# A change to a kernel

A Trainium2 kernel in raw Bass. Each change is traced through the code before it is run; then its result is given, and at the end why.

## The inputs

From the reference program:

~~~python
kernel_name = 'mk_macaron_d1_jaxref_r8_c31123'
_drawn_inputs = setup_inputs
def setup_inputs(seed: int=0):
    np.random.seed(seed)
    _w = jnp.asarray
    def _L0_attn_setup():
        import jax, jax.numpy as jnp
        import numpy as np
        HIDDEN = 128
        HEADS = 16
        HEAD_DIM = HIDDEN // HEADS
        key = jax.random.key(seed)
        ks = jax.random.split(key, 9)
        s = 1.0 / np.sqrt(HIDDEN)
        def lin(kw, kb):
            W = jax.random.uniform(kw, (HIDDEN, HIDDEN), jnp.float32, -s, s)
            b = jax.random.uniform(kb, (HIDDEN,), jnp.float32, -s, s)
            return (W, b)
        Wq, bq = lin(ks[0], ks[1])
        Wk, bk = lin(ks[2], ks[3])
        Wv, bv = lin(ks[4], ks[5])
        Wo, bo = lin(ks[6], ks[7])
        x = jax.random.normal(ks[8], (2, 256, HIDDEN), jnp.float32)
        return {'x': x, 'Wq': Wq, 'bq': bq, 'Wk': Wk, 'bk': bk, 'Wv': Wv, 'bv': bv, 'Wo': Wo, 'bo': bo}
    _L0_attn_in = _L0_attn_setup()
    def _L0_ffn_setup():
        import jax, jax.numpy as jnp
        import numpy as np
        K = 2
        key = jax.random.key(seed)
        ks = jax.random.split(key, 7)
        B, S, D, E = (2, 256, 128, 8)
        H = 4 * D
        sd = 1.0 / np.sqrt(D)
        sh = 1.0 / np.sqrt(H)
        return {'x': jax.random.normal(ks[0], (B, S, D), jnp.float32), 'Wr': jax.random.normal(ks[1], (D, E), jnp.float32) * sd, 'br': jax.random.normal(ks[2], (E,), jnp.float32) * sd, 'W1': jax.random.normal(ks[3], (E, D, H), jnp.float32) * sd, 'b1': jax.random.normal(ks[4], (E, H), jnp.float32) * sd, 'W2': jax.random.normal(ks[5], (E, H, D), jnp.float32) * sh, 'b2': jax.random.normal(ks[6], (E, D), jnp.float32) * sh}
    _L0_ffn_in = _L0_ffn_setup()
    _d = {'L0_attn_x': _L0_attn_in['x'], 'L0_attn_Wq': _L0_attn_in['Wq'], 'L0_attn_bq': _L0_attn_in['bq'], 'L0_attn_Wk': _L0_attn_in['Wk'], 'L0_attn_bk': _L0_attn_in['bk'], 'L0_attn_Wv': _L0_attn_in['Wv'], 'L0_attn_bv': _L0_attn_in['bv'], 'L0_attn_Wo': _L0_attn_in['Wo'], 'L0_attn_bo': _L0_attn_in['bo'], 'L0_ffn_Wr': _L0_ffn_in['Wr'], 'L0_ffn_br': _L0_ffn_in['br'], 'L0_ffn_W1': _L0_ffn_in['W1'], 'L0_ffn_b1': _L0_ffn_in['b1'], 'L0_ffn_W2': _L0_ffn_in['W2'], 'L0_ffn_b2': _L0_ffn_in['b2']}
    _x0 = _d['L0_attn_x']
    _d['L0_attn_x'] = jax.random.normal(jax.random.fold_in(jax.random.key(seed), 1), (8, 512, 128), dtype=_x0.dtype)
    del _x0
    return _d
def setup_inputs(seed=0):
    import zlib
    import numpy as np
    out = dict(_drawn_inputs(seed))
    spreads = {}
    factors = {'L0_attn_Wq': 2.751, 'L0_attn_bq': 8.0, 'L0_attn_Wk': 2.67, 'L0_attn_bk': 8.0}
    for name, (base, spread) in spreads.items():
        noise = np.random.default_rng([zlib.crc32(name.encode()), seed]).standard_normal(out[name].shape)
        drawn = base * np.exp(spread * noise) if base else spread * noise
        out[name] = jnp.asarray(drawn.astype(out[name].dtype))
    for name, factor in factors.items():
        out[name] = (out[name] * factor).astype(out[name].dtype)
    return out
~~~

## The kernel

This version passes the check below. Parts that the changes do not touch are left out, as marked.

~~~python
from contextlib import ExitStack
import concourse.bass as bass
from concourse import mybir
F32 = mybir.dt.float32
BF16 = mybir.dt.bfloat16
I32 = mybir.dt.int32
ALU = mybir.AluOpType
ACT = mybir.ActivationFunctionType
AX = mybir.AxisListType
P = 128
F32R = mybir.dt.float32r
BANK = 512
TOKENS = 8 * 512
TT = TOKENS // P
NB = 8
S = 512
BT = S // P
HEADS = 16
HD = 8
G = 4
J = HEADS // G
D = 128
E = 8
H = 512
HC = H // P
TOPK = 2
NT = TOPK * TOKENS // P + E - 1
MAXT = TOKENS // P
EPS = 1e-5
B1_AT, B2_AT, W2_AT = H, H + HC, H + HC + D
WROW = W2_AT + HC * D
AHEAD = 4
LAG = 6
HOTS = 4
CHUNKS = 4
CT = TT // CHUNKS
SEQS = 2
PARTS = 4 * HD
SHIFT = PARTS
DEN = HD
SPARE = {(0, 0): "turn_max", (0, 1): "turn_acc", (0, 2): "q", (0, 3): "k",
# ... lines 42 to 44 left out
BEFORE = ("turn_attn", "project")
NEXT = ("q", "k", "v")
STATISTICS = ((1, 1), (1, 3), (2, 1), (2, 3))
def build(nc, x_in, wr_in, br_in, experts, wqkv_in, wo_in, bqk_in, bvo_in, out):
    with ExitStack() as ctx:
        def sb(name, shape, dt=F32):
            return ctx.enter_context(nc.sbuf_tensor(name, shape, dt))
        def sem(name):
            return ctx.enter_context(nc.semaphore(name))
        psum = ctx.enter_context(nc.psum_tensor("psum", [P, 8, BANK], F32))
        xn_rows = nc.dram_tensor("xn_rows", [TOKENS, D], F32).ap()
        y_rows = nc.dram_tensor("y_rows", [TOPK * TOKENS + NT * P, D], F32).ap()
# ... lines 57 to 62 left out
        weight = sb("weight", [P, TOPK, TT])
# ... lines 64 to 66 left out
        wr = sb("wr", [D, E])
        br = sb("br", [P, E])
        before = sb("before", [P, P], BF16)
        ones_bf = sb("ones_bf", [P, P], BF16)
        e_rev = sb("e_rev", [P, TT, E])
        tile_steps = sb("tile_steps", [P, E, MAXT])
        tile_no = sb("tile_no", [P, NT, E])
        restart = sb("restart", [P, E, TT])
        ones_e = sb("ones_e", [P, E])
        lane = sb("lane", [P, P])
        block_no = sb("block_no", [P, NT])
        row_no = sb("row_no", [P, TOPK, TT])
        unused_no = sb("unused_no", [P, NT])
        w_all = sb("w_all", [P, E, WROW])
        wqkv = sb("wqkv", [D, 3, D])
        wo = sb("wo", [D, D])
        bqk = sb("bqk", [P, 2])
        bvo = sb("bvo", [P, 2, D])
        qk_rows = nc.dram_tensor("qk_rows", [2, 2, P, S], F32).ap()
        max_rows = nc.dram_tensor("max_rows", [2, J, S], F32).ap()
        qx = sb("qx", [P, G, J, S], F32R)
        kx = sb("kx", [P, G, J, S], F32R)
        with ExitStack() as ffn_only:
            def sb_ffn(name, shape, dt=F32):
                return ffn_only.enter_context(nc.sbuf_tensor(name, shape, dt))
# ... lines 92 to 105 left out
            ends = sb_ffn("ends", [P, E])
            base = sb_ffn("base", [P, E])
            where = sb_ffn("where", [P, TT, E])
            where_j = sb_ffn("where_j", [P, TT, E])
            slot_f = sb_ffn("slot_f", [P, TOPK, TT])
            slot = sb_ffn("slot", [P, TOPK, TT], I32)
            lane_int = sb_ffn("lane_int", [P, TOPK, TT], I32)
            block_int = sb_ffn("block_int", [P, TOPK, TT], I32)
            slot_lane = sb_ffn("slot_lane", [P, TOPK, TT])
            slot_block = sb_ffn("slot_block", [P, TOPK, TT])
            past = sb_ffn("past", [P, NT, E])
            expert_f = sb_ffn("expert_f", [P, NT])
            expert = sb_ffn("expert", [P, NT], I32)
            in_lane = sb_ffn("in_lane", [P, HOTS, TOPK, P])
            in_block = sb_ffn("in_block", [P, HOTS, TOPK, NT])
            unused = sb_ffn("unused", [P, NT])
            row_f = sb_ffn("row_f", [P, NT])
            row_of = sb_ffn("row_of", [P, NT], I32)
            token = sb_ffn("token", [P, NT], I32)
            w_up = sb_ffn("w_up", [P, AHEAD, W2_AT])
            xs = sb_ffn("xs", [P, AHEAD, D])
            xsT = sb_ffn("xsT", [P, 2, P])
            hT = sb_ffn("hT", [P, 2, HC, P])
            ys = sb_ffn("ys", [P, AHEAD, D])
# ... lines 130 to 183 left out
        dve_step = sem("dve_step")
# ... lines 185 to 189 left out
        xnT_sb = sem("xnT_sb")
        routed_ps = sem("routed_ps")
        gap_ready = sem("gap_ready")
        gap_exp = sem("gap_exp")
        picked_ready = sem("picked_ready")
        counts_ps = sem("counts_ps")
        slots_ready = sem("slots_ready")
        pool_hot = sem("pool_hot")
        dve_hot = sem("dve_hot")
        slot_map_ps = sem("slot_map_ps")
        tokens_ready = sem("tokens_ready")
        w_up_sb = sem("w_up_sb")
        xs_in = [sem(f"xs_in{i}") for i in range(AHEAD)]
        xsT_ps = sem("xsT_ps")
        xsT_sb = sem("xsT_sb")
        h_ps = sem("h_ps")
        h_act = sem("h_act")
        h_dve = sem("h_dve")
        y_ps = sem("y_ps")
# ... lines 209 to 217 left out
        stored = sem("stored")
        ps_st = [psum[:, 2 * i:2 * i + 2, :] for i in range(2)]
        ps_s = [psum[:, 4 + i, :] for i in range(2)]
        ps_acc = psum[:, 6, :]
        ps_spare = psum[:, 7, :]
        ps_t = [psum[:, 6 + i, :] for i in range(2)]
        ps_slot_map = psum[:, 2, 0:NT]
        ps_h = [[psum[:, 2 * i + c // 2, c % 2 * P:(c % 2 + 1) * P] for c in range(HC)] for i in range(2)]
        ps_y = [psum[:, 4 + i, 0:D] for i in range(2)]
        ps_score = psum[:, 5, 0:TT * E].rearrange("p (t e) -> p t e", e=E)
        ps_rank = psum[:, 0, 0:TT * E].rearrange("p (t e) -> p t e", e=E)
        ps_total = psum[:, 1, 0:TT * E].rearrange("p (t e) -> p t e", e=E)
        xn_rows_v = xn_rows.rearrange("(t p) d -> p t d", p=P)
        y_rows_v = y_rows[0:TOPK * TOKENS].rearrange("(j b t p) d -> b p t j d", p=P, j=TOPK, t=BT)
        x_v = x_in.rearrange("(t p) d -> p t d", p=P)
        out_v = out.rearrange("(t p) d -> p t d", p=P)
        PHASES = 2
        QKX = 16 * 5
        def one(i):
            return bass.ds(i, 1)
        def wait(eng, semaphore, count):
            if not isinstance(count, int) or count > 0:
                eng.wait_ge(semaphore, count)
        def wait_alone(eng, semaphore, count, carrier=sp_waited):
            if not isinstance(count, int) or count > 0:
                eng.wait_ge(semaphore, count)
                eng.sem_inc(carrier, 1)
# ... lines 245 to 250 left out
        def tasks(g, c, first, after):
# ... lines 252 to 258 left out
            return what
        def done(n):
            return n + 3
        def tile_of(p, i, k):
            return p * NT + 4 * i + k, (p * NT + k) % 2
        def uses_of(p, k):
            return p * ((NT + AHEAD - 1 - k) // AHEAD)
# ... lines 266 to 275 left out
        def _(pool):
            n = [0]
            def step(ins):
                ins.then_inc(pool_step, 1)
                n[0] += 1
                pool.wait_ge(pool_step, n[0])
# ... lines 282 to 292 left out
            step(nc.gpsimd.iota(e_rev[:], [[0, TT], [-1, E]], base=E, channel_multiplier=0,
                                allow_small_or_imprecise_dtypes=True))
            step(nc.gpsimd.iota(tile_steps[:], [[0, E], [P, MAXT]], base=0, channel_multiplier=0,
                                allow_small_or_imprecise_dtypes=True))
            nc.gpsimd.iota(tile_no[:], [[1, NT], [0, E]], base=0, channel_multiplier=0,
                           allow_small_or_imprecise_dtypes=True).then_inc(pool_step, 1)
            n[0] += 1
            pool.wait_ge(pool_step, n[0])
            step(nc.gpsimd.iota(lane[:], [[1, P]], base=0, channel_multiplier=0, allow_small_or_imprecise_dtypes=True))
            step(nc.gpsimd.iota(block_no[:], [[1, NT]], base=0, channel_multiplier=0,
                                allow_small_or_imprecise_dtypes=True))
            step(nc.gpsimd.iota(unused_no[:], [[P, NT]], base=1 + TOPK * TOKENS, channel_multiplier=1,
                                allow_small_or_imprecise_dtypes=True))
            nc.gpsimd.iota(row_no[:], [[TOKENS, TOPK], [P, TT]], base=1, channel_multiplier=1,
                           allow_small_or_imprecise_dtypes=True).then_inc(consts, 1)
            def attention_consts():
                step(nc.gpsimd.memset(qx[:].bitcast(F32), 0.0))
                step(nc.gpsimd.memset(kx[:].bitcast(F32), 0.0))
                nc.gpsimd.memset(kx[SHIFT:SHIFT + 2].bitcast(F32), 1.0).then_inc(at_consts, 1)
                pool.wait_ge(at_consts, 1)
# ... lines 313 to 316 left out
            def add_bo(b):
                wait_alone(pool, xb_ready, b + 1, pool_waited)
                nc.gpsimd.tensor_tensor(x[:, bass.ds(4 * b, BT), :], x[:, bass.ds(4 * b, BT), :],
                                        bvo[:, 1:2, :].to_broadcast([P, BT, D]), ALU.add).then_inc(bo_added, 1)
            def combine(b):
                wait_alone(pool, rows_in[0], 16 * TOPK * (b + 1), pool_waited)
                for j in range(TOPK):
                    part = rows[:, 0, :, j, :]
                    nc.gpsimd.tensor_tensor(part, part, weight[:, j, bass.ds(BT * b, BT)].unsqueeze(2).to_broadcast([P, BT, D]),
                                            ALU.mult).then_inc(seq_weighted[j], 1)
                seq = x[:, bass.ds(BT * b, BT), :]
                wait_alone(pool, seq_weighted[0], b + 1, pool_waited)
                nc.gpsimd.tensor_tensor(seq, seq, rows[:, 0, :, 0, :], ALU.add).then_inc(seq_first, 1)
                wait_alone(pool, seq_weighted[1], b + 1, pool_waited)
                wait_alone(pool, seq_first, b + 1, pool_waited)
                nc.gpsimd.tensor_tensor(seq, seq, rows[:, 0, :, 1, :], ALU.add).then_inc(seq_combined, 1)
                wait_alone(pool, seq_combined, b + 1, pool_waited)
            def norm(b):
                pool.wait_ge(var_ready, CHUNKS + b + 1)
                nc.gpsimd.tensor_tensor(rstd[:, 0:BT], var_eps[:, 0:BT], neg_half[:, 0:BT], ALU.pow).then_inc(rstd_ready, 1)
                wait_alone(pool, rstd_ready, CHUNKS + b + 1, pool_waited)
                wait_alone(pool, xbT_ps, b, pool_waited)
                nc.gpsimd.tensor_tensor(xb[:], x[:, bass.ds(BT * b, BT), :], meanvar[:, 0:BT, 0:1].to_broadcast([P, BT, D]),
                                        ALU.subtract).then_inc(centered, 1)
                pool.wait_ge(centered, b + 1)
                nc.gpsimd.tensor_tensor(xb[:], xb[:], rstd[:, 0:BT].unsqueeze(2).to_broadcast([P, BT, D]), ALU.mult).then_inc(xb_ready, 1)
            def attention():
                combine(0)
                norm(0)
                step(nc.gpsimd.memset(vx[:], 0.0))
                step(nc.gpsimd.memset(vx[:, :, :, DEN:DEN + 1], 1.0))
                add_bo(0)
                combine(1)
                norm(1)
                for g in range(G):
                    expand_v(0, g)
                def run(b, first, after):
                    if after:
                        add_bo(b + 1)
                    if not first:
                        expand_v(b, G - 1)
                    if after == 2:
                        combine(b + 2)
                    if after:
                        expand_v(b + 1, 0)
                        expand_v(b + 1, 1)
                    if after == 2:
                        norm(b + 2)
                    if after:
                        expand_v(b + 1, 2)
                sequences(pool, run)
# ... lines 368 to 400 left out
        def _(sp):
# ... lines 402 to 440 left out
            def scattered(p):
                for k in range(AHEAD):
                    sp.wait_ge(y_out[k], 16 * uses_of(p + 1, k))
            def load_results(b, at=0):
                for j in range(TOPK):
                    sp.dma_start(rows[:, at, :, j, :], y_rows_v[one(b), :, :, j, :].rearrange("b p t d -> p (b t) d")).then_inc(rows_in[at], 16)
            def attention():
                scattered(0)
                load_results(0)
                wait_alone(sp, seq_combined, 1)
                load_results(1)
                store_qk(0, 0)
                store_qk(0, 1)
                for g in range(G - 1):
                    expand_qk(0, g)
                place_max(0, 0)
                def run(b, first, after):
                    expand_qk(b, G - 1)
                    if after == 2:
                        wait_alone(sp, seq_combined, b + 2)
                        load_results(b + 2)
                    place_max(b, 1)
                    if after:
                        store_qk(b + 1, 0)
                        store_qk(b + 1, 1)
                        expand_qk(b + 1, 0)
                    place_max(b, 2)
                    if after:
                        expand_qk(b + 1, 1)
                    place_max(b, 3)
                    if after:
                        expand_qk(b + 1, 2)
                        place_max(b + 1, 0)
                sequences(sp, run)
# ... lines 475 to 490 left out
            sp.wait_ge(stored, 16 * NB)
        @block.scalar
        def _(act):
            def front(p):
                for q in range(TT // 4):
                    g = p * (TT // 4) + q
                    act.wait_ge(xnT_ps, g + 1)
                    act.wait_ge(routed_ps, done(g - 2))
                    nc.scalar.activation(xnT[:, q % 2, :], ps_t[q % 2], ACT.Copy).then_inc(xnT_sb, 1)
                act.wait_ge(gap_ready, p + 1)
                nc.scalar.activation(gap[:], gap[:], ACT.Exp).then_inc(gap_exp, 1)
            def fetch(p, i, k):
                n, _ = tile_of(p, i, k)
                e = act.value_load(expert[0:1, one(4 * i + k)], min_val=0, max_val=E - 1)
                wait(act, y_sb, done(n - AHEAD))
                nc.scalar.activation(w_up[:, k % AHEAD, :], w_all[:, one(e), 0:W2_AT], ACT.Copy).then_inc(w_up_sb, 1)
            def hidden(p, i, k):
                n, b = tile_of(p, i, k)
                act.wait_ge(h_ps, done(n))
                act.wait_ge(w_up_sb, done(n))
                act.wait_ge(y_ps, done(n - 2))
                for c in range(HC // 2):
                    last = nc.scalar.activation(hT[:, b, c, :], ps_h[b][c], ACT.Relu,
                                                bias=w_up[:, k % AHEAD, B1_AT + c:B1_AT + c + 1])
                last.then_inc(h_act, 1)
            def turn_x_out(b):
                act.wait_ge(xbT_ps, b + 1)
                wait(act, v_ps, b)
                nc.scalar.activation(xbT[:], ps_spare, ACT.Copy).then_inc(xbT_sb, 1)
            def high(b, which):
                act.wait_ge(qk_ps, 2 * b + which + 1)
                wait(act, qk_stored[which], 16 * b)
                parts = (q_parts, k_parts)[which]
                nc.scalar.activation(parts[:, 0, :], ps_spare, ACT.Identity, bias=bqk[:, which:which + 1]).then_inc(qk_high, 1)
            def turn_attn_out(b):
                act.wait_ge(attn_turned, b + 1)
                wait(act, o_ps, b)
                nc.scalar.activation(attnT[:], ps_spare, ACT.Copy).then_inc(attnT_sb, 1)
            def max_high_part(b, g):
                u = 4 * b + g
                act.wait_ge(maxT_ps, u + 1)
                wait(act, max_stored, 16 * u)
                nc.scalar.activation(max_parts[:, 0, :], ps_spare[0:J, :], ACT.Copy).then_inc(max_high, 1)
            def exps(b, g, c, half):
                step = 16 * b + 4 * g + c
                act.wait_ge(st_ps, 2 * step + half + 1)
                wait(act, pv_ps, step - 1)
                nc.scalar.activation(probs[:, c % 2, 2 * half:2 * half + 2, :], ps_st[half], ACT.Exp,
                                     scale=HD ** -0.5).then_inc(exp_sb, 1)
            def acc_done(b, g):
                u = 4 * b + g
                act.wait_ge(pv_ps, 4 * u + 4)
                wait(act, acc_turned, u - 1)
                nc.scalar.activation(acc_sb[:, g % 2, :], ps_acc, ACT.Copy).then_inc(acc_out, 1)
            def attention():
                turn_x_out(0)
                high(0, 0)
                high(0, 1)
                turn_x_out(1)
                max_high_part(0, 0)
                def run(b, first, after):
                    for g in range(G):
                        for c in range(BT):
                            what = tasks(g, c - 1, first, after) if c else tasks(g - 1, BT - 1, first, after)
                            if what == "turn_max":
                                at = (4 * g + c - 1) // 4 + 1
                                max_high_part(b + at // G, at % G)
                            elif what == "turn_x":
                                turn_x_out(b + 2)
                            elif what == "q":
                                high(b + 1, 0)
                            elif what == "k":
                                high(b + 1, 1)
                            elif what == "turn_attn":
                                turn_attn_out(b - 1)
                            exps(b, g, c, 0)
                            exps(b, g, c, 1)
                            if c == 0 and not (first and g == 0):
                                acc_done(b - (g == 0), (g - 1) % G)
                sequences(act, run)
                acc_done(NB - 1, G - 1)
                turn_attn_out(NB - 1)
            for s in (xnT_sb, h_act, w_up_sb):
                act.sem_inc(s, 2)
            for p in range(PHASES):
                if p == 1:
                    attention()
                front(p)
                act.wait_ge(slots_ready, p + 1)
                if p == 0:
                    act.wait_ge(experts_in, 16 * E)
                fetch(p, 0, 0)
                fetch(p, 0, 1)
                hidden(p, 0, 0)
                def step(i, k, up1, up2):
                    if up2:
                        fetch(p, i, k + 2)
                    if up1:
                        hidden(p, i, k + 1)
                tiles(act, step)
        @block.tensor
        def _(pe):
# ... lines 593 to 595 left out
            def front(p):
                first = p * (TT // 4)
                for q in range(TT // 4 + 1):
                    if q < TT // 4:
                        pe.wait_ge(xn_ready, first + q + 1)
                        pe.wait_ge(xnT_sb, done(first + q - 2))
                        for j in range(4):
                            mm = nc.tensor.transpose(ps_t[q % 2][:, j * P:(j + 1) * P], xn[:, 4 * q + j, :], ident[:])
                        mm.then_inc(xnT_ps, 1)
                    if q:
                        pe.wait_ge(xnT_sb, done(first + q - 1))
                        for j in range(4):
                            mm = nc.tensor.matmul(ps_score[:, 4 * (q - 1) + j, :], xnT[:, (q - 1) % 2, j * P:(j + 1) * P], wr[:],
                                                  start=True, stop=True)
                        mm.then_inc(routed_ps, 1)
                pe.wait_ge(picked_ready, p + 1)
                rhs = picked[:].rearrange("p t e -> p (t e)")
                nc.tensor.matmul(psum[:, 0, 0:TT * E], before[:], rhs, start=True, stop=True)
                nc.tensor.matmul(psum[:, 1, 0:TT * E], ones_bf[:], rhs, start=True, stop=True).then_inc(counts_ps, 1)
                for t in range(TT):
                    pe.wait_ge(pool_hot, p * TT + t + 1)
                    pe.wait_ge(dve_hot, p * TT + t + 1)
                    for j in range(TOPK):
                        mm = nc.tensor.matmul(ps_slot_map, in_lane[:, t % HOTS, j, :], in_block[:, t % HOTS, j, :],
                                              start=(t == 0 and j == 0), stop=(t == TT - 1 and j == TOPK - 1))
                    mm.then_inc(slot_map_ps, 1)
            def turn(p, i, k):
                n, b = tile_of(p, i, k)
                at = k % AHEAD
                pe.wait_ge(xs_in[at], 16 * (uses_of(p, at) + i + k // AHEAD + 1))
                pe.wait_ge(xsT_sb, done(n - 2))
                nc.tensor.transpose(ps_t[b][:, 0:P], xs[:, at, :], ident[:]).then_inc(xsT_ps, 1)
            def up(p, i, k):
                n, b = tile_of(p, i, k)
                pe.wait_ge(xsT_sb, done(n))
                pe.wait_ge(w_up_sb, done(n))
                pe.wait_ge(h_act, done(n - 2))
                pe.wait_ge(h_dve, done(n - 2))
                for c in range(HC):
                    mm = nc.tensor.matmul(ps_h[b][c], w_up[:, k % AHEAD, c * P:(c + 1) * P], xsT[:, b, :],
                                          start=True, stop=True)
                mm.then_inc(h_ps, 1)
            def down(p, i, k):
                n, b = tile_of(p, i, k)
                e = pe.value_load(expert[0:1, one(4 * i + k)], min_val=0, max_val=E - 1)
                pe.wait_ge(h_act, done(n))
                pe.wait_ge(h_dve, done(n))
                pe.wait_ge(y_sb, done(n - 2))
                for c in range(HC):
                    mm = nc.tensor.matmul(ps_y[b], hT[:, b, c, :],
                                          w_all[:, one(e), W2_AT + c * D:W2_AT + (c + 1) * D].rearrange("p e n -> p (e n)"),
                                          start=(c == 0), stop=(c == HC - 1))
                mm.then_inc(y_ps, 1)
            def turn_x(b):
                pe.wait_ge(xb_ready, b + 1)
                for j in range(BT):
                    mm = nc.tensor.transpose(ps_spare[:, j * P:(j + 1) * P], xb[:, j, :], ident[:])
                mm.then_inc(xbT_ps, 1)
            def project_qk(b, which):
                pe.wait_ge(xbT_sb, b + 1)
                nc.tensor.matmul(ps_spare, wqkv[:, which, :], xbT[:], start=True, stop=True).then_inc(qk_ps, 1)
            def project_v(b):
                for j in range(BT):
                    mm = nc.tensor.matmul(ps_spare[:, j * P:(j + 1) * P], xbT[:, j * P:(j + 1) * P], wqkv[:, 2, :],
                                          start=True, stop=True)
                mm.then_inc(v_ps, 1)
            def turn_attn(b):
                pe.wait_ge(attn_ready, 4 * b + 4)
                for c in range(BT):
                    mm = nc.tensor.transpose(ps_spare[:, c * P:(c + 1) * P], attn[:, c, :, :].rearrange("p h d -> p (h d)"), ident[:])
                mm.then_inc(attn_turned, 1)
            def project_out(b):
                pe.wait_ge(attnT_sb, b + 1)
                for c in range(BT):
                    mm = nc.tensor.matmul(ps_spare[:, c * P:(c + 1) * P], attnT[:, c * P:(c + 1) * P], wo[:],
                                          start=True, stop=True)
                mm.then_inc(o_ps, 1)
            def turn_max(b, g):
                pe.wait_ge(s_max, 16 * (4 * b + g) + 16)
# ... lines 675 to 708 left out
            def attention():
                pe.wait_ge(at_loaded, 16 * 4)
                pe.wait_ge(at_consts, 1)
                turn_x(0)
                project_qk(0, 0)
                pe.wait_ge(qk_low, 1)
                project_qk(0, 1)
                pe.wait_ge(qk_low, 2)
                project_v(0)
                pe.wait_ge(v_sb, 1)
                turn_x(1)
                for u in range(2):
                    for j in range(J):
                        for c in range(BT):
                            scores(0, u, j, c)
                    if u == 0:
                        pe.wait_ge(xbT_sb, 2)
                        turn_max(0, 0)
                def run(b, first, after):
                    for g in range(G):
                        ahead = not (after == 0 and g >= 2)
                        for c in range(BT):
                            for half in range(2):
                                shifted(b, g, c, half)
                            for i in range(BT):
                                if i == 3:
                                    spare_task(b, g, c, first, after)
                                if ahead:
                                    scores(b + (g + 2) // G, (g + 2) % G, c, i)
                                if i == 1:
                                    if c:
                                        values(b, g, c - 1)
                                    elif not (first and g == 0):
                                        values(b - (g == 0), (g - 1) % G, BT - 1)
                sequences(pe, run)
                values(NB - 1, G - 1, BT - 1)
                pe.wait_ge(attn_ready, 4 * NB - 1)
                turn_acc(NB - 1, G - 1)
                turn_attn(NB - 1)
                project_out(NB - 1)
# ... lines 749 to 809 left out
                def step(i, k, up1, up2):
                    if up2:
                        turn(p, i, k + 2)
                    if up1:
                        up(p, i, k + 1)
                    down(p, i, k)
                tiles(pe, step)
        @block.vector
        def _(dve):
            n = [0]
            def step(ins):
                ins.then_inc(dve_step, 1)
                n[0] += 1
                dve.wait_ge(dve_step, n[0])
# ... lines 824 to 826 left out
            def front(p):
                for q in range(CHUNKS + 1):
                    if q < CHUNKS:
                        if p == 0:
                            dve.wait_ge(x_loaded[q], 16)
                        chunk = range(CT * q, CT * q + CT)
                        for t in chunk:
                            last = nc.vector.bn_stats(stats[:, t, :], x[:, t, :])
                        step(last)
                        for t in chunk:
                            last = nc.vector.bn_aggr(meanvar[:, t, :], stats[:, t, :])
                        step(last)
                        part = slice(CT * q, CT * q + CT)
                        nc.vector.tensor_scalar(var_eps[:, part], meanvar[:, part, 1], EPS, None, ALU.add).then_inc(var_ready, 1)
                    if q:
                        dve.wait_ge(rstd_ready, p * (CHUNKS + NB) + q)
                        for t in range(CT * (q - 1), CT * q):
                            last = nc.vector.tensor_scalar(xn[:, t, :], x[:, t, :], meanvar[:, t, 0:1], rstd[:, t:t + 1],
                                                           ALU.subtract, ALU.mult)
                            if t % 4 == 3:
                                last.then_inc(xn_ready, 1)
            def route(p):
                def over_e(ap):
                    return ap.unsqueeze(2).to_broadcast([P, TT, E])
                if p == 0:
                    dve.wait_ge(router_in, 32)
                dve.wait_ge(routed_ps, done((p + 1) * (TT // 4) - 1))
                step(nc.vector.tensor_tensor(score[:], ps_score, br[:].unsqueeze(1).to_broadcast([P, TT, E]), ALU.add))
                for j in range(TOPK):
                    s = score if j == 0 else score2
                    step(nc.vector.tensor_reduce(best[j][:], s[:], AX.X, ALU.max))
                    step(nc.vector.tensor_tensor(hit[:], s[:], over_e(best[j][:]), ALU.is_equal))
                    step(nc.vector.tensor_tensor(hit[:], hit[:], e_rev[:], ALU.mult))
                    step(nc.vector.tensor_reduce(key[:], hit[:], AX.X, ALU.max))
                    step(nc.vector.tensor_tensor(pick[j][:], e_rev[:], over_e(key[:]), ALU.is_equal))
                    if j == 0:
                        step(nc.vector.scalar_tensor_tensor(score2[:], pick[0][:], -3e38, score[:], ALU.mult, ALU.add))
                nc.vector.tensor_tensor(picked[:], pick[0][:], pick[1][:], ALU.add).then_inc(picked_ready, 1)
                nc.vector.tensor_tensor(gap[:], best[1][:], best[0][:], ALU.subtract).then_inc(gap_ready, 1)
                dve.wait_ge(gap_exp, p + 1)
                step(nc.vector.tensor_scalar(den[:], gap[:], 1.0, None, ALU.add))
                step(nc.vector.reciprocal(den[:], den[:]))
                step(nc.vector.tensor_scalar(weight[:, 0, :], den[:], 0.5, None, ALU.mult))
                step(nc.vector.tensor_tensor(weight[:, 1, :], weight[:, 0, :], gap[:], ALU.mult))
                dve.wait_ge(counts_ps, p + 1)
                step(nc.vector.tensor_copy(totals[:], ps_total.rearrange("p t e -> p e t")))
                step(nc.vector.tensor_tensor_scan(running[:].rearrange("p e t -> p (e t)"), restart[:].rearrange("p e t -> p (e t)"),
                                                  totals[:].rearrange("p e t -> p (e t)"), 0.0, ALU.mult, ALU.add))
                step(nc.vector.tensor_tensor(fill[:], running[:, :, TT - 1:TT].to_broadcast([P, E, MAXT]), tile_steps[:], ALU.is_gt))
                step(nc.vector.tensor_reduce(tiles_e[:], fill[:], AX.X, ALU.add))
                step(nc.vector.tensor_tensor_scan(ends[:], ones_e[:], tiles_e[:], 0.0, ALU.mult, ALU.add))
                step(nc.vector.tensor_tensor(base[:], ends[:], tiles_e[:], ALU.subtract))
                step(nc.vector.tensor_scalar(base[:], base[:], float(P), None, ALU.mult))
                step(nc.vector.tensor_tensor(running[:], running[:], totals[:], ALU.subtract))
                step(nc.vector.tensor_tensor(running[:], running[:], base[:].unsqueeze(2).to_broadcast([P, E, TT]), ALU.add))
                step(nc.vector.tensor_tensor(where[:], ps_rank, running[:].rearrange("p e t -> p t e"), ALU.add))
                for j in range(TOPK):
                    step(nc.vector.tensor_tensor(where_j[:], where[:], pick[j][:], ALU.mult))
                    step(nc.vector.tensor_reduce(slot_f[:, j, :], where_j[:], AX.X, ALU.add))
                step(nc.vector.tensor_copy(slot[:], slot_f[:]))
                nc.vector.tensor_scalar(lane_int[:], slot[:], P - 1, None, ALU.bitwise_and)
                step(nc.vector.tensor_scalar(block_int[:], slot[:], P.bit_length() - 1, None, ALU.logical_shift_right))
                nc.vector.tensor_copy(slot_lane[:], lane_int[:])
                nc.vector.tensor_copy(slot_block[:], block_int[:])
                step(nc.vector.tensor_tensor(past[:], tile_no[:], ends[:].unsqueeze(1).to_broadcast([P, NT, E]), ALU.is_ge))
                step(nc.vector.tensor_reduce(expert_f[:], past[:], AX.X, ALU.add))
                nc.vector.tensor_scalar(expert[:], expert_f[:], float(E - 1), None, ALU.min).then_inc(slots_ready, 1)
            def slot_map(p):
                dve.wait_ge(slots_ready, p + 1)
                with dve.Fori(0, TT // HOTS) as i:
                    for k in range(HOTS):
                        t = HOTS * i + k
                        dve.wait_ge(slot_map_ps, p * TT + t + 1)
                        nc.vector.tensor_scalar(in_lane[:, k, 1, :], lane[:], slot_lane[:, 1, one(t)], None, ALU.is_equal)
                        for j in range(TOPK):
                            last = nc.vector.tensor_scalar(in_block[:, k, j, :], block_no[:], slot_block[:, j, one(t)],
                                                           row_no[:, j, one(t)], ALU.is_equal, ALU.mult)
                        last.then_inc(dve_hot, 1)
                dve.wait_ge(slot_map_ps, (p + 1) * TT + HOTS)
                step(nc.vector.tensor_scalar(unused[:], ps_slot_map, 0.0, None, ALU.is_equal))
                step(nc.vector.tensor_tensor(unused[:], unused[:], unused_no[:], ALU.mult))
                step(nc.vector.tensor_tensor(row_f[:], ps_slot_map, unused[:], ALU.add))
                step(nc.vector.tensor_scalar(row_of[:], row_f[:], -1.0, None, ALU.add))
                nc.vector.tensor_scalar(token[:], row_of[:], TOKENS - 1, None, ALU.bitwise_and).then_inc(tokens_ready, 1)
            def turned(p, i, k):
                n, b = tile_of(p, i, k)
                dve.wait_ge(xsT_ps, done(n))
                dve.wait_ge(h_ps, done(n - 2))
                nc.vector.tensor_copy(xsT[:, b, :], ps_t[b][:, 0:P]).then_inc(xsT_sb, 1)
            def hidden(p, i, k):
                n, b = tile_of(p, i, k)
                dve.wait_ge(h_ps, done(n))
                dve.wait_ge(w_up_sb, done(n))
                dve.wait_ge(y_ps, done(n - 2))
                for c in range(HC // 2, HC):
                    last = nc.vector.tensor_scalar(hT[:, b, c, :], ps_h[b][c], w_up[:, k % AHEAD, B1_AT + c:B1_AT + c + 1],
                                                   0.0, ALU.add, ALU.max)
                last.then_inc(h_dve, 1)
            def result(p, i, k):
                n, b = tile_of(p, i, k)
                dve.wait_ge(y_ps, done(n))
                wait(dve, y_out[k], 16 * (uses_of(p, k) + i))
                nc.vector.tensor_tensor(ys[:, k, :], ps_y[b], w_up[:, k, B2_AT:B2_AT + D], ALU.add).then_inc(y_sb, 1)
            def combine():
                for t in range(TT):
                    b = t // BT
                    seq = rows[:, b % SEQS, t % BT, :, :]
                    if t % BT == 0:
                        dve.wait_ge(rows_in[b % SEQS], 16 * TOPK * (b // SEQS + 1 + (0 if b % SEQS else NB)))
                    step(nc.vector.scalar_tensor_tensor(x[:, t, :], seq[:, 0, :], weight[:, 0, t:t + 1], x[:, t, :],
                                                        ALU.mult, ALU.add))
                    nc.vector.scalar_tensor_tensor(x[:, t, :], seq[:, 1, :], weight[:, 1, t:t + 1], x[:, t, :],
                                                   ALU.mult, ALU.add).then_inc(combined, 1)
            def take_in(b, j):
                if j == 0:
                    dve.wait_ge(seq_combined, b + 1)
                    wait(dve, xb_ready, b)
                nc.vector.bn_stats(stats[:, j, :], x[:, one(BT * b + j), :].rearrange("p o d -> p (o d)")).then_inc(seq_stats, 1)
            def moments(b):
                wait_alone(dve, seq_stats, BT * (b + 1), dve_waited)
                for j in range(BT):
                    last = nc.vector.bn_aggr(meanvar[:, j, :], stats[:, j, :])
                step_counted(last, seq_meanvar, b + 1)
                nc.vector.tensor_scalar(var_eps[:, 0:BT], meanvar[:, 0:BT, 1], EPS, None, ALU.add).then_inc(var_ready, 1)
            def low(b, which):
                dve.wait_ge(qk_high, 2 * b + which + 1)
                parts = (q_parts, k_parts)[which]
                nc.vector.scalar_tensor_tensor(parts[:, 1, :], ps_spare, bqk[:, which:which + 1], parts[:, 0, :].bitcast(F32),
                                               ALU.add, ALU.subtract).then_inc(qk_low, 1)
            def v_done(b):
                dve.wait_ge(v_ps, b + 1)
# ... lines 958 to 972 left out
            def step_counted(ins, semaphore, count):
                ins.then_inc(semaphore, 1)
                dve.wait_ge(semaphore, count)
# ... lines 976 to 989 left out
            def attention():
                for j in range(BT):
                    take_in(0, j)
                moments(0)
                low(0, 0)
                low(0, 1)
                v_done(0)
                for j in range(BT):
                    take_in(1, j)
                moments(1)
                for u in range(2):
                    for j in range(J):
                        for c in range(BT):
                            maximum(0, u, j, c)
                    if u == 0:
                        max_done(0, 0)
                def finish(b, g, what):
                    if what == "turn_max":
                        max_done(b + (g + 1) // G, (g + 1) % G)
                    elif what == "turn_acc":
                        normalize(b - (g == 0), (g - 1) % G)
                    elif what == "q":
                        low(b + 1, 0)
                    elif what == "k":
                        low(b + 1, 1)
                    elif what == "v":
                        v_done(b + 1)
                    elif what == "project":
                        out_done(b - 1)
                def run(b, first, after):
                    for g in range(G):
                        ahead = not (after == 0 and g >= 2)
                        for c in range(BT):
                            at = 4 * g + c - 1
                            if at >= 0:
                                finish(b, at // 4, tasks(at // 4, at % 4, first, after))
                            for i in range(BT):
                                if ahead:
                                    maximum(b + (g + 2) // G, (g + 2) % G, c, i)
                            if after == 2 and (g, c) in STATISTICS:
                                take_in(b + 2, STATISTICS.index((g, c)))
                            if after == 2 and (g, c) == STATISTICS[-1]:
                                moments(b + 2)
                sequences(dve, run)
                normalize(NB - 1, G - 1)
                out_done(NB - 1)
                dve.wait_ge(o_sb, NB)
            for p in range(PHASES):
                if p == 1:
                    attention()
                front(p)
                route(p)
                slot_map(p)
                turned(p, 0, 0)
                turned(p, 0, 1)
                hidden(p, 0, 0)
                def tile_step(i, k, up1, up2):
                    if up2:
                        turned(p, i, k + 2)
                    if up1:
                        hidden(p, i, k + 1)
                    result(p, i, k)
                tiles(dve, tile_step)
            combine()
def kernel(**inputs):
# ... lines 1055 to 1073 left out
    t = {k: nc.dram_tensor("in_" + k, v.shape, F32, kind="ExternalInput").ap() for k, v in arrays.items()}
    out = nc.dram_tensor("out", (TOKENS, D), F32, kind="ExternalOutput").ap()
# ... lines 1076 to 1079 left out
~~~

## The check

Each version is built for the chip and then run in the instruction-level simulator with its race detector on. The run must end, and the outputs must be finite and agree with the reference within bounds. A version can fail by a data race, a semaphore race, a deadlock, NaN or inf, wrong values, a read of memory that it has not written, or a refusal by the build. The simulator fills memory that was never written with NaN and refuses most reads of bytes that still belong to an earlier tile.

## Change 1, to the kernel above

~~~diff
--- before.py
+++ after.py
@@ -74,7 +74,7 @@
         restart = sb("restart", [P, E, TT])
         ones_e = sb("ones_e", [P, E])
         lane = sb("lane", [P, P])
-        block_no = sb("block_no", [P, NT])
+        tile_count = sb("tile_count", [P, NT])
         row_no = sb("row_no", [P, TOPK, TT])
         unused_no = sb("unused_no", [P, NT])
         w_all = sb("w_all", [P, E, WROW])
@@ -112,12 +112,13 @@
             lane_int = sb_ffn("lane_int", [P, TOPK, TT], I32)
             block_int = sb_ffn("block_int", [P, TOPK, TT], I32)
             slot_lane = sb_ffn("slot_lane", [P, TOPK, TT])
-            slot_block = sb_ffn("slot_block", [P, TOPK, TT])
+            slot_tile = sb_ffn("slot_tile", [P, TOPK, TT])
             past = sb_ffn("past", [P, NT, E])
             expert_f = sb_ffn("expert_f", [P, NT])
             expert = sb_ffn("expert", [P, NT], I32)
             in_lane = sb_ffn("in_lane", [P, HOTS, TOPK, P])
-            in_block = sb_ffn("in_block", [P, HOTS, TOPK, NT])
+            in_tile = sb_ffn("in_tile", [P, HOTS, TOPK, NT])
+            tile_row = sb_ffn("tile_row", [P, HOTS, TOPK, NT])
             unused = sb_ffn("unused", [P, NT])
             row_f = sb_ffn("row_f", [P, NT])
             row_of = sb_ffn("row_of", [P, NT], I32)
@@ -196,6 +197,7 @@
         slots_ready = sem("slots_ready")
         pool_hot = sem("pool_hot")
         dve_hot = sem("dve_hot")
+        rows_hot = sem("rows_hot")
         slot_map_ps = sem("slot_map_ps")
         tokens_ready = sem("tokens_ready")
         w_up_sb = sem("w_up_sb")
@@ -299,7 +301,7 @@
             n[0] += 1
             pool.wait_ge(pool_step, n[0])
             step(nc.gpsimd.iota(lane[:], [[1, P]], base=0, channel_multiplier=0, allow_small_or_imprecise_dtypes=True))
-            step(nc.gpsimd.iota(block_no[:], [[1, NT]], base=0, channel_multiplier=0,
+            step(nc.gpsimd.iota(tile_count[:], [[1, NT]], base=0, channel_multiplier=0,
                                 allow_small_or_imprecise_dtypes=True))
             step(nc.gpsimd.iota(unused_no[:], [[P, NT]], base=1 + TOPK * TOKENS, channel_multiplier=1,
                                 allow_small_or_imprecise_dtypes=True))
@@ -497,8 +499,6 @@
                     act.wait_ge(xnT_ps, g + 1)
                     act.wait_ge(routed_ps, done(g - 2))
                     nc.scalar.activation(xnT[:, q % 2, :], ps_t[q % 2], ACT.Copy).then_inc(xnT_sb, 1)
-                act.wait_ge(gap_ready, p + 1)
-                nc.scalar.activation(gap[:], gap[:], ACT.Exp).then_inc(gap_exp, 1)
             def fetch(p, i, k):
                 n, _ = tile_of(p, i, k)
                 e = act.value_load(expert[0:1, one(4 * i + k)], min_val=0, max_val=E - 1)
@@ -577,8 +577,17 @@
                     attention()
                 front(p)
                 act.wait_ge(slots_ready, p + 1)
+                for t in range(TT):
+                    act.wait_ge(dve_hot, p * TT + t + 1)
+                    act.wait_ge(slot_map_ps, p * TT + t + 1)
+                    for j in range(TOPK):
+                        last = nc.scalar.activation(tile_row[:, t % HOTS, j, :], in_tile[:, t % HOTS, j, :], ACT.Copy,
+                                                    scale=row_no[:, j, t:t + 1])
+                    last.then_inc(rows_hot, 1)
                 if p == 0:
                     act.wait_ge(experts_in, 16 * E)
+                act.wait_ge(gap_ready, p + 1)
+                nc.scalar.activation(gap[:], gap[:], ACT.Exp).then_inc(gap_exp, 1)
                 fetch(p, 0, 0)
                 fetch(p, 0, 1)
                 hidden(p, 0, 0)
@@ -608,15 +617,15 @@
                             mm = nc.tensor.matmul(ps_score[:, 4 * (q - 1) + j, :], xnT[:, (q - 1) % 2, j * P:(j + 1) * P], wr[:],
                                                   start=True, stop=True)
                         mm.then_inc(routed_ps, 1)
-                pe.wait_ge(picked_ready, p + 1)
+                pe.wait_ge(picked_ready, CHUNKS * (p + 1))
                 rhs = picked[:].rearrange("p t e -> p (t e)")
                 nc.tensor.matmul(psum[:, 0, 0:TT * E], before[:], rhs, start=True, stop=True)
                 nc.tensor.matmul(psum[:, 1, 0:TT * E], ones_bf[:], rhs, start=True, stop=True).then_inc(counts_ps, 1)
                 for t in range(TT):
                     pe.wait_ge(pool_hot, p * TT + t + 1)
-                    pe.wait_ge(dve_hot, p * TT + t + 1)
+                    pe.wait_ge(rows_hot, p * TT + t + 1)
                     for j in range(TOPK):
-                        mm = nc.tensor.matmul(ps_slot_map, in_lane[:, t % HOTS, j, :], in_block[:, t % HOTS, j, :],
+                        mm = nc.tensor.matmul(ps_slot_map, in_lane[:, t % HOTS, j, :], tile_row[:, t % HOTS, j, :],
                                               start=(t == 0 and j == 0), stop=(t == TT - 1 and j == TOPK - 1))
                     mm.then_inc(slot_map_ps, 1)
             def turn(p, i, k):
@@ -846,28 +855,24 @@
                             if t % 4 == 3:
                                 last.then_inc(xn_ready, 1)
             def route(p):
-                def over_e(ap):
-                    return ap.unsqueeze(2).to_broadcast([P, TT, E])
                 if p == 0:
                     dve.wait_ge(router_in, 32)
-                dve.wait_ge(routed_ps, done((p + 1) * (TT // 4) - 1))
-                step(nc.vector.tensor_tensor(score[:], ps_score, br[:].unsqueeze(1).to_broadcast([P, TT, E]), ALU.add))
-                for j in range(TOPK):
-                    s = score if j == 0 else score2
-                    step(nc.vector.tensor_reduce(best[j][:], s[:], AX.X, ALU.max))
-                    step(nc.vector.tensor_tensor(hit[:], s[:], over_e(best[j][:]), ALU.is_equal))
-                    step(nc.vector.tensor_tensor(hit[:], hit[:], e_rev[:], ALU.mult))
-                    step(nc.vector.tensor_reduce(key[:], hit[:], AX.X, ALU.max))
-                    step(nc.vector.tensor_tensor(pick[j][:], e_rev[:], over_e(key[:]), ALU.is_equal))
-                    if j == 0:
-                        step(nc.vector.scalar_tensor_tensor(score2[:], pick[0][:], -3e38, score[:], ALU.mult, ALU.add))
-                nc.vector.tensor_tensor(picked[:], pick[0][:], pick[1][:], ALU.add).then_inc(picked_ready, 1)
-                nc.vector.tensor_tensor(gap[:], best[1][:], best[0][:], ALU.subtract).then_inc(gap_ready, 1)
-                dve.wait_ge(gap_exp, p + 1)
-                step(nc.vector.tensor_scalar(den[:], gap[:], 1.0, None, ALU.add))
-                step(nc.vector.reciprocal(den[:], den[:]))
-                step(nc.vector.tensor_scalar(weight[:, 0, :], den[:], 0.5, None, ALU.mult))
-                step(nc.vector.tensor_tensor(weight[:, 1, :], weight[:, 0, :], gap[:], ALU.mult))
+                def over_e(ap):
+                    return ap.unsqueeze(2).to_broadcast([P, CT, E])
+                for q in range(CHUNKS):
+                    part = slice(CT * q, CT * q + CT)
+                    dve.wait_ge(routed_ps, done(p * (TT // 4) + (q + 1) * (CT // 4) - 1))
+                    step(nc.vector.tensor_tensor(score[:, part], ps_score[:, part], br[:].unsqueeze(1).to_broadcast([P, CT, E]), ALU.add))
+                    for j in range(TOPK):
+                        s = (score if j == 0 else score2)[:, part]
+                        step(nc.vector.tensor_reduce(best[j][:, part], s, AX.X, ALU.max))
+                        step(nc.vector.tensor_tensor(hit[:, part], s, over_e(best[j][:, part]), ALU.is_equal))
+                        step(nc.vector.tensor_tensor(hit[:, part], hit[:, part], e_rev[:, part], ALU.mult))
+                        step(nc.vector.tensor_reduce(key[:, part], hit[:, part], AX.X, ALU.max))
+                        step(nc.vector.tensor_tensor(pick[j][:, part], e_rev[:, part], over_e(key[:, part]), ALU.is_equal))
+                        if j == 0:
+                            step(nc.vector.scalar_tensor_tensor(score2[:, part], pick[0][:, part], -3e38, score[:, part], ALU.mult, ALU.add))
+                    nc.vector.tensor_tensor(picked[:, part], pick[0][:, part], pick[1][:, part], ALU.add).then_inc(picked_ready, 1)
                 dve.wait_ge(counts_ps, p + 1)
                 step(nc.vector.tensor_copy(totals[:], ps_total.rearrange("p t e -> p e t")))
                 step(nc.vector.tensor_tensor_scan(running[:].rearrange("p e t -> p (e t)"), restart[:].rearrange("p e t -> p (e t)"),
@@ -887,10 +892,17 @@
                 nc.vector.tensor_scalar(lane_int[:], slot[:], P - 1, None, ALU.bitwise_and)
                 step(nc.vector.tensor_scalar(block_int[:], slot[:], P.bit_length() - 1, None, ALU.logical_shift_right))
                 nc.vector.tensor_copy(slot_lane[:], lane_int[:])
-                nc.vector.tensor_copy(slot_block[:], block_int[:])
+                nc.vector.tensor_copy(slot_tile[:], block_int[:])
                 step(nc.vector.tensor_tensor(past[:], tile_no[:], ends[:].unsqueeze(1).to_broadcast([P, NT, E]), ALU.is_ge))
                 step(nc.vector.tensor_reduce(expert_f[:], past[:], AX.X, ALU.add))
                 nc.vector.tensor_scalar(expert[:], expert_f[:], float(E - 1), None, ALU.min).then_inc(slots_ready, 1)
+            def mix(p):
+                nc.vector.tensor_tensor(gap[:], best[1][:], best[0][:], ALU.subtract).then_inc(gap_ready, 1)
+                dve.wait_ge(gap_exp, p + 1)
+                step(nc.vector.tensor_scalar(den[:], gap[:], 1.0, None, ALU.add))
+                step(nc.vector.reciprocal(den[:], den[:]))
+                step(nc.vector.tensor_scalar(weight[:, 0, :], den[:], 0.5, None, ALU.mult))
+                step(nc.vector.tensor_tensor(weight[:, 1, :], weight[:, 0, :], gap[:], ALU.mult))
             def slot_map(p):
                 dve.wait_ge(slots_ready, p + 1)
                 with dve.Fori(0, TT // HOTS) as i:
@@ -899,8 +911,7 @@
                         dve.wait_ge(slot_map_ps, p * TT + t + 1)
                         nc.vector.tensor_scalar(in_lane[:, k, 1, :], lane[:], slot_lane[:, 1, one(t)], None, ALU.is_equal)
                         for j in range(TOPK):
-                            last = nc.vector.tensor_scalar(in_block[:, k, j, :], block_no[:], slot_block[:, j, one(t)],
-                                                           row_no[:, j, one(t)], ALU.is_equal, ALU.mult)
+                            last = nc.vector.tensor_scalar(in_tile[:, k, j, :], tile_count[:], slot_tile[:, j, one(t)], None, ALU.is_equal)
                         last.then_inc(dve_hot, 1)
                 dve.wait_ge(slot_map_ps, (p + 1) * TT + HOTS)
                 step(nc.vector.tensor_scalar(unused[:], ps_slot_map, 0.0, None, ALU.is_equal))
@@ -1040,6 +1051,7 @@
                 front(p)
                 route(p)
                 slot_map(p)
+                mix(p)
                 turned(p, 0, 0)
                 turned(p, 0, 1)
                 hidden(p, 0, 0)
~~~

### Trace

1. Hunks in order.
- `block_no` becomes `tile_count` and `slot_block` becomes `slot_tile`, same shapes.
- `in_block` becomes `in_tile`; new SBUF buffer `tile_row` [P, 4, 2, 71] in the `ffn_only` scope.
- New semaphore `rows_hot`.
- The GpSimd iota writes `tile_count`.
- ScalarE `front` loses the `gap_ready` wait and the Exp on `gap`.
- ScalarE main loop gains 32 trips that scale `in_tile` by `row_no` into `tile_row` (`dve_hot`, `slot_map_ps`, `rows_hot`), then the moved Exp.
- TensorE waits for `picked_ready` at `CHUNKS * (p + 1)`, waits on `rows_hot` instead of `dve_hot`, and reads `tile_row`.
- VectorE `route` runs in 4 chunks of 8 token tiles, reads `ps_score[:, part]` (PSUM bank 5), waits on `routed_ps` per chunk.
- New `mix` holds `gap`, `den`, `weight`, called after `slot_map`.
- `slot_map` writes a plain `is_equal` mask into `in_tile`.

2. Constants. TT = 32, CT = 8, NT = 2·4096/128 + 7 = 71, HOTS = 4. `done(n) = n + 3`, so a semaphore counted with `done` starts at 2, as `act.sem_inc(s, 2)` prints for `xnT_sb`. The old wait `done((p + 1) * (TT // 4) - 1)` is 10 for p = 0, which is 2 plus the 8 score groups. The old final wait `(p + 1) * TT + HOTS` on `slot_map_ps` is 36, which implies a start value of 4. The lines that preset `routed_ps` and `slot_map_ps` are left out. `tile_row` adds 4·2·71·4 = 2272 bytes per partition; the total cannot be formed because some allocations are left out.

3. Names. `tile_count` is written by the iota ahead of the `row_no` iota that increments `consts`. `slot_tile` is written in `route`, and `step(... past ...)` follows it before `slots_ready`, which `slot_map` waits on. `in_tile` is written by VectorE, `tile_row` by ScalarE before `rows_hot`. Each new name has a writer before its first read.

4. The chunked `routed_ps` waits. `done(p * (TT // 4) + (q + 1) * (CT // 4) - 1)` for p = 0 gives done(1) = 4, done(3) = 6, done(5) = 8, done(7) = 10. With the start value 2 these mean 2, 4, 6 and 8 score groups complete. For p = 1 the values are 12, 14, 16, 18. Each group writes 4 token tiles, so chunk 0 reads tiles 0 to 7 after groups 0 and 1. The bytes read are written and ordered.

5. Is bank 5 free while chunk 0 is read? `ps_score = psum[:, 5, 0:TT * E]` is 256 fp32 columns in one bank on all 128 partitions. Chunk 0 reads columns 0 to 63. TensorE group 2 writes `ps_score[:, 8 + j, :]`, columns 64 to 95, same bank, same four quadrants. Its loop trip q = 3 waits on `xn_ready`, `xnT_sb` at done(1) and `xnT_sb` at done(2). VectorE raised `xn_ready` in its own `front`, before `route`. ScalarE raises `xnT_sb` after `xnT_ps` and `routed_ps`. No wait in groups 2 to 7 depends on anything VectorE does in `route`; the first such wait is `picked_ready`, after the loop. In the other direction VectorE waits only for `routed_ps` ≥ 4, which says nothing of groups 2 to 7. So the chunk 0 `tensor_tensor` read of bank 5 is unordered against the writes of groups 2 to 7, chunk 1 against groups 4 to 7, chunk 2 against groups 6 and 7. Only chunk 3 waits for all 8. The Trainium skill, "PSUM — Partial Sum Buffer", states that a TensorE write and a VectorE read on one bank and quadrant collide even at disjoint columns, and that PSUM must be guarded by bank and quadrant, not by address. The old wait for 10 kept the two apart. This is a PSUM bank conflict in phase 0, in the first `route`.

6. `picked_ready`. Four increments per phase, all from VectorE; TensorE waits for 4, then 8. The count 4 needs all four chunks of `picked`. Within a chunk each read follows a `step`. The `picked` write has no `step`, but its only reader is TensorE. No fault here.

7. The new ScalarE loop, progress. With start value 4, `slot_map_ps` ≥ t + 1 means TensorE finished trip t − 4. Trips 0 to 3: VectorE passes at once, `dve_hot` reaches 4, ScalarE scales and raises `rows_hot`, TensorE runs. Trip 4: VectorE waits for 5, TensorE trip 0. Trip 31: waits for 32, TensorE trip 27. Every `slot_map_ps` wait in the loops points to an earlier trip, and within a trip the waits run from VectorE to ScalarE to TensorE. GpSimd's producer of `pool_hot` is left out.

8. The new ScalarE loop, slot reuse. Can VectorE overwrite `in_tile[:, k]` at trip t while ScalarE still reads trip t − 4? VectorE waits on TensorE trip t − 4, which waited on `rows_hot` ≥ t − 3, attached to the last activation of that trip. Can ScalarE overwrite `tile_row[:, t % HOTS]` under the matmul of trip t − 4? `act.wait_ge(slot_map_ps, p * TT + t + 1)` closes that. `in_lane[:, k, 1, :]` lost its direct `dve_hot` wait on TensorE, but `rows_hot` follows ScalarE's `dve_hot` wait, so the chain remains.

9. Operands and values. The activation is SBUF to SBUF in fp32 with a [128, 1] pointer scale `row_no[:, j, t:t + 1]`; the Trainium skill, "ScalarE: Activation LUTs", gives scale as an immediate or a per-partition pointer, and it does not say whether Copy is restricted in this. A mask of 0 or 1 times a row number up to 8192 is exact, so `tile_row` equals the old `in_block`. ScalarE is ordered after the `row_no` iota through VectorE's `consts` wait, which is left out.

10. The moved Exp and `mix`. VectorE finishes `slot_map`, which needs TensorE's 32 trips and so ScalarE's loop, then raises `gap_ready`. ScalarE has left its loop, waits on `experts_in` and `gap_ready`, runs Exp and raises `gap_exp`. Its `fetch` comes after, and VectorE's `turned` comes after `mix`, so no cycle forms. `best[0]` and `best[1]` are complete for all chunks and not rewritten before `mix`. `weight` for p = 0 is written before VectorE's `result` calls, from which the `rows_in` chain to GpSimd's `combine` follows. For p = 1 it is rewritten after attention, later than before.

11. Weighing. The renames, the `rows_hot` chain and `mix` show no fault on the printed lines. The pointer scale on Copy is a small open risk at build time. The one fault found is step 5: the missing order between VectorE's reads of bank 5 and TensorE's later score matmuls holds on every schedule, and arises in the first `route`. The bytes are disjoint, so the run passes only if the check ignores bank sharing or needs a real overlap in time that does not occur. The forecast is a data race in the form of a PSUM bank conflict on bank 5.

Verdict before the run: it fails with a data race (chance of passing: 17 in 100).

### Result

The version failed with a data race.

~~~text
PsumBankConflict: PSUM bank conflict (core 0): DVE READ(psum) and the earlier PE WRITE(psum) both use PSUM bank 5, partitions 0-31, and nothing orders them: the earlier instruction is PE instruction #36 and engine DVE is only synchronized with PE instructions through #20.
Prior Instruction I-3802 :  PE Matmult out=[dt.float32@psum_set+2680:[[4096, 128], [1, 8]]] in=[dt.float32@wr_set:[[8, 128], [1, 8]], dt.float32@xnT_set+896:[[1024, 128], [1, 128]]] start_tensor_calc=True stop_tensor_calc=True tile_size=(128, 128) tile_position=(0, 0)  update:S[routed_ps]++1
Current Instruction I-7550 : DVE TensorTensor wait:S[routed_ps]>=4 out=[dt.float32@score_set:[[256, 128], [1, 64]]] in=[dt.float32@psum_set+2560:[[4096, 128], [1, 64]], dt.float32@br_set:[[8, 128], [0, 8], [1, 8]]] op=AluOpType.add  update:S[dve_step]++1
~~~

## Trying a fix

Step 5 found this. Address 2680 is bank 5, columns 120 to 127: the last matmul of score group 3, PE #36. `routed_ps` at 4 covers groups 0 and 1, through PE #20, while DVE reads columns 0 to 63. Each chunk needs its own bank.

~~~diff
--- before.py
+++ after.py
@@ -227,5 +227,5 @@
         ps_h = [[psum[:, 2 * i + c // 2, c % 2 * P:(c % 2 + 1) * P] for c in range(HC)] for i in range(2)]
         ps_y = [psum[:, 4 + i, 0:D] for i in range(2)]
-        ps_score = psum[:, 5, 0:TT * E].rearrange("p (t e) -> p t e", e=E)
+        ps_score = [psum[:, 2 + q, 0:CT * E].rearrange("p (t e) -> p t e", e=E) for q in range(CHUNKS)]
         ps_rank = psum[:, 0, 0:TT * E].rearrange("p (t e) -> p t e", e=E)
         ps_total = psum[:, 1, 0:TT * E].rearrange("p (t e) -> p t e", e=E)
@@ -615,5 +615,6 @@
                         pe.wait_ge(xnT_sb, done(first + q - 1))
                         for j in range(4):
-                            mm = nc.tensor.matmul(ps_score[:, 4 * (q - 1) + j, :], xnT[:, (q - 1) % 2, j * P:(j + 1) * P], wr[:],
+                            mm = nc.tensor.matmul(ps_score[4 * (q - 1) // CT][:, 4 * (q - 1) % CT + j, :],
+                                                  xnT[:, (q - 1) % 2, j * P:(j + 1) * P], wr[:],
                                                   start=True, stop=True)
                         mm.then_inc(routed_ps, 1)
@@ -863,5 +864,5 @@
                     part = slice(CT * q, CT * q + CT)
                     dve.wait_ge(routed_ps, done(p * (TT // 4) + (q + 1) * (CT // 4) - 1))
-                    step(nc.vector.tensor_tensor(score[:, part], ps_score[:, part], br[:].unsqueeze(1).to_broadcast([P, CT, E]), ALU.add))
+                    step(nc.vector.tensor_tensor(score[:, part], ps_score[q], br[:].unsqueeze(1).to_broadcast([P, CT, E]), ALU.add))
                     for j in range(TOPK):
                         s = (score if j == 0 else score2)[:, part]
~~~

The four chunks take banks 2 to 5, and each `routed_ps` wait covers every score write to the bank it releases. The slot map reuses bank 2 only after `picked_ready`. In phase 1, `attnT_sb` and `xn_ready` order the attention reads of these banks before the scores. No space is added. The remaining risks are a left-out use of `ps_score` and an order on `row_no` or `pool_hot` that left-out lines decide. Chance of passing: 86 in 100.

The patched version passed the check.

The run confirms that, in the simulator, banks 2 to 5 are free for the scores in both phases; the patched version was not run on a chip. The patch cures the fault with no added wait, and gives up only single-bank scores. "Each chunk needs its own bank" is too strong: one wait for all groups before chunk 0 would also order the accesses, at the cost of the chunked overlap.

## Why change 1 failed

The rule comes from the Trainium skill, "PSUM — Partial Sum Buffer": a TensorE write and a VectorE read on one bank and quadrant collide even at disjoint columns. Before the change, the single wait at done(7) = 10 held the read back until all 8 score groups were written. On a chip the fault does harm when the accesses overlap in time: that page reports a collision error and mostly wrong data for the reader.

The trace in hindsight. The forecast of the change was right, and step 5 decided it. Its doubt in step 11 about bank sharing is settled: missing order suffices, and disjoint bytes do not help.

Steps 2, 4 and 7 rested on start values of `routed_ps` and `slot_map_ps` inferred from the printed waits, since the lines that preset them are left out. Steps 7 and 9 rested on the left-out `pool_hot` producer and `consts` wait. The patched version alters only the `ps_score` definition and its uses, so its pass settles, in the simulator, the doubts on the pointer scale with Copy and on the left-out order of `row_no` and `pool_hot`, and bears out the `rows_hot` chain and `mix`.

To carry over. When one wait before a PSUM read is split into per-chunk waits so that VectorE starts while TensorE still writes, check which bank and quadrant each chunk and each later matmul occupies. Disjoint columns of one bank and quadrant do not keep the two engines apart.
